# A change to a kernel

A Trainium2 kernel in raw Bass. Each change is traced through the code before it is run; then its result is given, and at the end why.

## The inputs

The reference program's inputs, by name, type and shape:

~~~text
L0_attn_x: float32 [8, 1024, 512]
L0_attn_Wq: float32 [512, 512]
L0_attn_bq: float32 [512]
L0_attn_Wk: float32 [512, 512]
L0_attn_bk: float32 [512]
L0_attn_Wv: float32 [512, 512]
L0_attn_bv: float32 [512]
L0_attn_Wo: float32 [512, 512]
L0_attn_bo: float32 [512]
L0_ffn_fast_b: float32 [16, 16]
L0_ffn_w_fc: float32 [2048, 512]
L0_ffn_w_proj: float32 [512, 2048]
L0_ffn_u: float32 [2048, 16]
L0_ffn_v: float32 [16, 512]
L0_ffn_gate: float32 []
~~~

## The kernel

This version passes the check below. Parts that the changes do not touch are left out, as marked.

~~~python
from contextlib import ExitStack
import concourse.bass as bass
from concourse import mybir
P = 128
BATCH, SEQ, D = 8, 1024, 512
HEADS, HD = 16, 32
HIDDEN, RANK = 2048, 16
WINDOW = 256
STEP = 256
TILES = STEP // P
PER_SEQ = SEQ // STEP
NSTEP = BATCH * PER_SEQ
KD = D // P
KH = HIDDEN // P
GROUP = P // HD
NGROUP = HEADS // GROUP
SLOTS = NGROUP * TILES * GROUP
# ... lines 18 to 20 left out
ST = 3 * HD
# ... lines 22 to 24 left out
LR = 6 * RANK
EXP_LN_SET = "natural_log_exp_and_others"
EPS = 1e-5
XS = 2.0 ** 11
NEG = -1e38
F32, F16, BF16, U32 = mybir.dt.float32, mybir.dt.float16, mybir.dt.bfloat16, mybir.dt.uint32
ALU, ACT, AX = mybir.AluOpType, mybir.ActivationFunctionType, mybir.AxisListType
A_STATS, A_NORM, A_SPLIT = {36: 0, 45: 1}, {38: 0, 47: 1}, {48: 0, 52: 1}
QK_SLOT = {27: (0, 0), 29: (0, 1), 31: (1, 0), 33: (1, 1), 39: (2, 0), 41: (2, 1), 47: (3, 0), 49: (3, 1)}
V_SLOT = {35: (0, 0), 37: (0, 1), 43: (1, 0), 45: (1, 1)}
# ... lines 35 to 42 left out
FF1_SLOT = {42 + 2 * m: m for m in range(8)}
# ... lines 44 to 54 stand in the diff
def need(eng, sem, value):
    if isinstance(value, int) and value <= 0:
        return
    eng.wait_ge(sem, value)
# ... lines 59 to 63 left out
class Iteration:
    def __init__(self, t, p):
        self.t, self.p = t, p
    def has(self, k):
        return not isinstance(self.t, int) or 0 <= self.t + k < NSTEP
    def step(self, k):
        return self.t + k, (self.p + k) % PER_SEQ
# ... lines 71 to 81 stand in the diff
        yield entry
def lagged(it, slot, lag):
    j = slot - lag
    back = 0 if j >= 0 else 1
# ... lines 86 to 89 left out
    hg, half, r = i // (2 * GROUP), i // GROUP % 2, i % GROUP
# ... lines 91 to 106 left out
def steps(nc, A, W, out):
    with ExitStack() as ctx:
        def sb(name, shape, dt):
            return ctx.enter_context(nc.sbuf_tensor(name, shape, dt))
        def bank(name):
            return ctx.enter_context(nc.psum_tensor(name, [P, 512], F32))
        def sem(name):
            return ctx.enter_context(nc.semaphore(name))
        xa = sb("xa", [P, TILES, D], F32)
        xs = sb("xs", [P, 2, D], F16)
        xT = sb("xT", [P, 2, KD, STEP], F16)
        qk32 = sb("qk32", [P, 2, STEP], F32)
        qkp = sb("qkp", [P, NGROUP, 2, 2, STEP], F16)
        QK3 = W["QK3"]
        Q3, K3 = QK3[:, :, 0, :], QK3[:, :, 1:, :].rearrange("p h b n -> p h (b n)")
        V = sb("V", [P, SEQ // P, D], F32)
        NSM, NPT = 3, 12
# ... lines 124 to 132 left out
        PT = sb("PT", [P, NPT, 3, P], F32)
        OT = sb("OT", [P, 2, NGROUP, STEP], F16)
        yb = sb("yb", [P, TILES, D], F32)
        x1 = sb("x1", [P, 2, TILES, D], F32)
        x2T = sb("x2T", [P, 2, KD, STEP], F16)
# ... lines 138 to 143 left out
        lnmv = sb("lnmv", [P, 4, 2], F32)
        lnve = sb("lnve", [P, 4, 1], F32)
        lnrs = sb("lnrs", [P, 4, 2], F32)
        Sb = [bank("S0"), bank("S1")]
# ... lines 148 to 160 stand in the diff
        u_stack = V[:, 4:6].rearrange("p c d -> p (c d)").bitcast(BF16).rearrange("p (m c) -> p m c", m=KH)
# ... lines 162 to 167 left out
        u_in, u_sc, u_r, u_part, vp, vsq = carve(
            x1[:].rearrange("p a i d -> p (a i d)"), (KH * RANK, KH * RANK, KH * RANK, 3 * KH * RANK // 2, KD * LR, KD * RANK))
# ... lines 170 to 187 stand in the diff
            S_full S_done S_exp lse_done isum_done shift_cd shift_a shift_b parts_hi parts_done shift_in shift_done
# ... lines 189 to 192 left out
        M = {n: sem(n) for n in names}
        NA = 6
# ... lines 195 to 203 left out
        def _(sp):
            def load_x(t, i):
# ... lines 206 to 218 stand in the diff
                if not isinstance(t, int):
                    split, used = sp.to_reg(split), sp.to_reg(used)
                sp.wait_ge(W["consts"], 1)
                sp.wait_ge(M["b_xl"], split)
                need(sp, M["F_full1"], used)
                sp.dma_start(x2T[:, :, :, i * P:(i + 1) * P].rearrange("p a k n -> p (a k) n"),
# ... lines 225 to 255 stand in the diff
                sp.dma_start(W["bo"][:], A["bo"].rearrange("(a d) -> a d", a=1).to_broadcast([P, D])).then_inc(M["small1"], 16)
                sp.dma_start(u_in, A["u"].rearrange("(m p) r -> p m r", p=P)).then_inc(M["small1"], 16)
                sp.dma_start(v_in, A["v"]).then_inc(M["small1"], 16)
# ... lines 259 to 270 stand in the diff
                if not isinstance(t, int):
                    made, used = sp.to_reg(made), sp.to_reg(used)
                sp.wait_ge(W["consts"], 1)
# ... lines 274 to 276 left out
            def stack(t, p, hg):
                ring = 1 + p % (RING // STEP)
                used = tiles_through(t - 1, (p - 1) % PER_SEQ, hg)
                if not isinstance(used, int):
                    used = sp.to_reg(used)
                sp.wait_ge(M["qk_hi_done"], t * NGROUP + hg + 1)
                sp.wait_ge(M["qk_lo_done"], t * NGROUP + hg + 1)
                need(sp, M["T_full"], used)
                for r in range(GROUP):
                    pieces = qkp[r * HD:(r + 1) * HD, hg].rearrange("p w a n -> p (w a) n")
                    for term, (qpart, kpart) in enumerate(((0, 0), (0, 1), (1, 0))):
                        kplace = 2 + kpart
                        sp.dma_start(QK3[term * HD:(term + 1) * HD, hg * GROUP + r, 0:ring + 1:ring],
                                     pieces[:, qpart:kplace + 1:kplace - qpart]).then_inc(M[f"stacked{hg}"], 16)
            def body(it):
                for s in range(SLOTS):
                    ok, t, p, j = lagged(it, s, LAG_SHIFT)
                    if ok and j % 8 == 7:
# ... lines 295 to 308 stand in the diff
                            sp.wait_ge(M["u_ready"], 1)
                            sp.dma_start(W["u"][:].rearrange("p (m n) -> p m n", m=KH),
                                         u_stack.rearrange("p m c -> p (m c)"),
                                         transpose=True).then_inc(M["u_turned"], 16)
                    for t, p, i in due(it, B_SPLIT, s, 2, -1):
                        if t == 0:
                            sp.wait_ge(M["f_turned0"], FFN_TURNS)
# ... lines 316 to 322 stand in the diff
                            sp.dma_start(xrow(out, t, i), yc[:, i, :]).then_inc(M[f"stored{i}"], 16)
# ... lines 324 to 333 left out
        def _(pe):
            def turn_columns(k, cols):
                pe.wait_ge(M["col_max"], k + 1)
                need(pe, M["max_read"], k)
                for j, c in enumerate(cols):
                    mm = pe.transpose(Fb[0][:, j * P:(j + 1) * P], c.to_broadcast([P, P]), idf)
                mm.then_inc(M["turned_max"], 1)
            def weights():
# ... lines 342 to 347 stand in the diff
                for k in range(KD):
                    mm = pe.matmul(Fb[0][:, k * LR:(k + 1) * LR], v_in[:, k * P:(k + 1) * P], fb6, start=True, stop=True)
                mm.then_inc(M["vp_full"], 1)
# ... lines 351 to 406 left out
            def product3(outp, a, b):
                n = 0
                for pa, pb in ((0, 0), (0, 1), (1, 0)):
                    for k in range(KD):
                        mm = pe.matmul(outp, a(pa, k), b(pb, k), start=(n == 0), stop=(n == 3 * KD - 1),
                                       skip_group_check=True)
                        n += 1
                return mm
# ... lines 415 to 451 stand in the diff
                if t == 0:
# ... lines 453 to 458 left out
            def hidden(t, m):
# ... lines 460 to 466 left out
                for half in range(2):
                    mc = 2 * m + half
# ... lines 469 to 475 stand in the diff
                if m == 0:
# ... lines 477 to 498 left out
            def body(it):
                for s in range(SLOTS):
# ... lines 501 to 503 left out
                    for k in prologue(it, CONST_SLOT, s, 1):
                        if k == 0:
# ... lines 506 to 513 stand in the diff
                    if ok and i % 8 == 7:
# ... lines 515 to 523 stand in the diff
                    for t, p, _ in due(it, Z_SLOT, s, 0, -1):
# ... lines 525 to 535 left out
        def _(act):
            c_score, c_q, c_k = (act.alloc_register(n) for n in ("c_score", "c_q", "c_k"))
            def weight_hi(w):
                act.wait_ge(M["w_scale"], w + 1)
                act.activation(w_split[w][:, :, 0, :], w_raw[w].rearrange("p (c i) -> p c i", c=KD), ACT.Identity,
# ... lines 541 to 564 stand in the diff
                s, c0 = (s1, 4 * n) if n < 4 else (s2p, 4 * (n - 4))
                ins = act.activation(f_junk[:, q * D:(q + 1) * D], f_raw[n][:, q * D:(q + 1) * D], ACT.Abs,
                                     accum_out=s[:, c0 + q:c0 + q + 1])
                if q == 3:
                    ins.then_inc(M["f_sums"], 1)
# ... lines 570 to 584 left out
            def exponentials_transposed(t, p, i):
                hg, half, r, n = tile_of(p, i)
# ... lines 587 to 594 stand in the diff
                               bias=1.0, scale=c_score).then_inc(M["T_exp"], 1)
# ... lines 596 to 609 stand in the diff
                act.wait_ge(M["A_full"], t * NA + QK_POS[hg] + 1)
                need(act, M["qk_hi_done"], t * NGROUP + hg)
# ... lines 612 to 643 left out
            def body(it):
                for s in range(SLOTS):
# ... lines 646 to 655 left out
# ... lines 656 to 673 stand in the diff
# ... lines 674 to 682 left out
        def _(v):
# ... lines 684 to 705 left out
            def weight_lo(w):
                v.wait_ge(M["w_hi"], w + 1)
                v.scalar_tensor_tensor(w_split[w][:, :, 1, :], w_raw[w].rearrange("p (c i) -> p c i", c=KD),
                                       sW[:, w:w + 1], w_split[w][:, :, 0, :], ALU.mult,
                                       ALU.subtract).then_inc(M["w_lo"], 1)
# ... lines 711 to 724 left out
            def value_consts():
                c = W["c"]
                then(v.scalar_tensor_tensor(bnd[:, 6:7], redA[:, 4:5], 1.01 * D, redA[:, 5:6], ALU.mult, ALU.add))
                inverse_powers(6, 7)
                v.scalar_tensor_tensor(c[:, 2:3], inv[:, 6:7], 2.0 ** 14 / XS, p2[:, 2:3], ALU.mult, ALU.mult)
                then(v.tensor_scalar(W["bv"][:], W["bv"][:], inv[:, 6:7], 2.0 ** 14, ALU.mult, ALU.mult))
            def value_max():
                v.wait_ge(M["small1"], 6 * 16)
                v.tensor_reduce(red[:, 5:6], W["bv"][:], AX.X, ALU.max, apply_absolute_value=True)
                weight_max(2, 4).then_inc(M["col_max"], 1)
            def value_scale():
# ... lines 736 to 742 stand in the diff
                v.tensor_reduce(red[:, 7:8], usq, AX.X, ALU.max)
                weight_max(3, 6).then_inc(M["col_max"], 1)
                then(v.tensor_copy(fb6.rearrange("p (g r) -> p g r", g=6),
                                   fbT.rearrange("p (g r) -> p g r", g=1).to_broadcast([RANK, 6, RANK])), "fb6_done")
            def output_scale():
                read_columns(3, redA[:, 6:8], 0, 2, ALU.max).then_inc(M["max_read"], 1)
                v.wait_ge(M["max_read"], 4)
# ... lines 750 to 788 stand in the diff
                if q == 3:
                    ins.then_inc(M["f_tern"], 1)
# ... lines 791 to 797 left out
                    v.tensor_reduce(vss[:, 0:1], vsq, AX.XY, ALU.add).then_inc(M["col_max"], 1)
# ... lines 799 to 839 left out
                    v.tensor_copy(W["s2"][:], Fb[0][:, :]).then_inc(M["s2_done"], 1)
# ... lines 841 to 858 left out
            def ln_stats(k, row, x, n):
                v.bn_stats(lnst[:, row, :], x).then_inc(M[k + "_st"], 1)
                settled_wait(v, W["consts"], M[k + "_st"], n + 1)
                v.bn_aggr(lnmv[:, row, :], lnst[:, row, :]).then_inc(M[k + "_mv"], 1)
# ... lines 863 to 876 stand in the diff
                v.tensor_tensor(split_of(t, i)[:, 1, :], xa[:, i, :], split_of(t, i)[:, 0, :], ALU.subtract).then_inc(M["a_xl"], 1)
            def v_evacuate(t, p, i):
                v.wait_ge(M["A_full"], t * NA + V_POS[i] + 1)
# ... lines 880 to 887 left out
                v.tensor_copy(qkp[:, hg, :, 0], qk32[:]).then_inc(M["qk_hi_done"], 1)
# ... lines 889 to 935 left out
                v.tensor_tensor(yc[:, i, :], Fb[i][:, :], W["s2"][:], ALU.mult).then_inc(M[f"F_free{i}"], 1)
# ... lines 937 to 946 left out
            def body(it):
                for s in range(SLOTS):
# ... lines 949 to 959 stand in the diff
                    for t, p, (i, half) in due(it, WO_SLOT, s, 1, -1):
                        if half == 1:
# ... lines 962 to 965 left out
# ... lines 966 to 972 stand in the diff
# ... lines 973 to 980 left out
                    for t, p, (i, piece) in due(it, FF2_SLOT, s, 2, -1):
# ... lines 982 to 991 stand in the diff
# ... lines 992 to 995 left out
                    for t, p, (i, piece) in due(it, FF2_SLOT, s, 4, -1):
                        if piece == FF2_PIECES - 1:
# ... lines 998 to 1009 stand in the diff
                        for n in prologue(it, PIECE_SLOT, s, 5 + q):
# ... lines 1011 to 1016 left out
        def _(g):
            def rstd(k, row, n):
# ... lines 1019 to 1034 stand in the diff
                g.memset(pow_ex, 0.5).then_inc(M["pool_ready"], 1)
# ... lines 1036 to 1041 stand in the diff
                g.affine_select(out=m2, in_=m2, compare_op=ALU.is_ge, fill=NEG, base=0,
# ... lines 1043 to 1053 left out
                for h in range(HEADS):
                    r = h % GROUP
                    last = g.tensor_copy(QK3[ST:P, h, 1:, :].rearrange("p b n -> p (b n)"),
                                         W["ksel"][ST:P, r:r + 1].to_broadcast([P - ST, RING]))
# ... lines 1058 to 1064 stand in the diff
                grp = nmax[:, hg % 2, :].rearrange("p (a r) -> p a r", a=TILES)
# ... lines 1066 to 1082 left out
                settled_wait(g, W["consts"], M["T_exp"], tiles_before(t, p) + n + 1)
# ... lines 1084 to 1107 left out
            def body(it):
                for s in range(SLOTS):
# ... lines 1110 to 1112 left out
                    ok, t, p, i = lagged(it, s, LAG_MASK)
# ... lines 1114 to 1124 stand in the diff
                            g.tensor_tensor(pow_out, pow_in, pow_ex, ALU.pow).then_inc(M["pow_done"], 1)
                    for t, p, (i, half) in due(it, WO_SLOT, s, 3, -1):
# ... lines 1127 to 1130 left out
                    for t, p, (i, piece) in due(it, FF2_SLOT, s, 3, -1):
                        if piece == FF2_PIECES - 1:
# ... lines 1133 to 1139 stand in the diff
                        first_residual(t, p, i)
# ... lines 1141 to 1145 left out
def build(nc, A, out):
    with ExitStack() as ctx:
# ... lines 1148 to 1155 stand in the diff
            "bo": sb("bo_rows", [P, D], F32), "bv": sb("bv_rows", [P, D], F32),
            "s2": sb("s2_rows", [P, D], F32),
            "mask": sb("mask", [P, WIN], F32),
            "nhalf": sb("nhalf", [P, 1], F32), "zsel": sb("zsel", [P, 2], F32),
            "c": sb("scales", [P, 14], F32), "c1": sb("c1", [P, KH], F32),
            "bqs": sb("bqs", [P, 2, KD], F32),
            "QK3": sb("QK3", [P, HEADS, 1 + RING // STEP, STEP], F16),
            "ksel": sb("ksel", [P, GROUP], F32),
            "consts": ctx.enter_context(nc.semaphore("consts_ready")),
        }
        steps(nc, A, W, out)
def kernel(**inputs):
# ... lines 1168 to 1171 left out
    arrays, A = {}, {}
    for name, a in inputs.items():
# ... lines 1174 to 1180 left out
        A[short] = nc.dram_tensor(f"in_{short}", a.shape, mybir.dt.from_np(a.dtype), kind="ExternalInput").ap()
# ... lines 1182 to 1185 left out
~~~

## The check

Each version is built for the chip and then run in the instruction-level simulator with its race detector on. The run must end, and the outputs must be finite and agree with the reference within bounds. A version can fail by a data race, a semaphore race, a deadlock, NaN or inf, wrong values, a read of memory that it has not written, or a refusal by the build. The simulator fills memory that was never written with NaN and refuses most reads of bytes that still belong to an earlier tile.

## Change 1, to the kernel above

~~~diff
--- before.py
+++ after.py
@@ -44,11 +44,16 @@
 FF2_PIECES = 4
 FF2_SLOT = {57: (0, 0), 58: (0, 1), 60: (0, 2), 62: (0, 3), 64: (1, 0), 66: (1, 1), 68: (1, 2), 72: (1, 3)}
 PIECES = 8
-WEIGHT_SLOT = {24: 2, 44: 3}
-PIECE_SLOT = {50 + 8 * n: n for n in range(PIECES)}
-PIECE_LOAD = {34: 2, 50: 3, 64: 4, 72: 5, 96: 6, 104: 7}
+QK_SECOND = {64 - 32: (0, 0), 65 - 32: (0, 1), 67 - 32: (1, 0), 68 - 32: (1, 1), 73 - 32: (2, 0), 74 - 32: (2, 1), 47: (3, 0), 49: (3, 1)}
+V_SECOND = {38: (0, 0), 39: (0, 1), 44: (1, 0), 45: (1, 1)}
+FIRST_STACK = {35: 0, 48: 2, 75: 3}
+FIRST_STACK_ACT = {40: 1}
+WO_TURN = {66: 0, 68: 1, 70: 2, 72: 3}
+PIECE_SLOT = {31: 0, 35: 1, 43: 2, 64: 3, 72: 4, 80: 5, 88: 6, 96: 7}
+PIECE_TURN = {40: 0, 47: 1, 58: 2, 76: 3, 84: 4, 92: 5, 100: 6, 106: 7}
+PIECE_LOAD = {36: 4, 74: 5, 78: 6, 90: 7}
 CONST_SLOT = {82: 0, 85: 1, 87: 2, 88: 3, 89: 4, 90: 5, 112: 6, 114: 7}
-FFN_TURNS = 2 * 4 * 16 + 2 * 16
+FFN_TURNS = PIECES // 2 * 16
 BEGIN, DRAIN = -2, 3
 LAG_EXP, LAG_PARTS, LAG_SHIFT, LAG_PLACE = 1, 2, 3, 5
 LAG_T, LAG_TEXP, LAG_MASK, LAG_PV, LAG_OT_HI, LAG_OT_LO = 12, 13, 14, 16, 17, 18
@@ -71,11 +76,13 @@
 def run_iterations(eng, body):
     for t in range(BEGIN, NSTEP + DRAIN):
         body(Iteration(t, t % PER_SEQ))
-def due(it, table, slot, lag, base):
+def due(it, table, slot, lag, base, second=None):
     for back in range(3):
-        entry = table.get(slot - lag + back * SLOTS)
-        if entry is not None and it.has(base - back):
-            yield (*it.step(base - back), entry)
+        if it.has(base - back):
+            t, p = it.step(base - back)
+            entry = (second if second and t == 1 else table).get(slot - lag + back * SLOTS)
+            if entry is not None:
+                yield t, p, entry
 def prologue(it, table, slot, lag):
     entry = table.get((it.t - BEGIN) * SLOTS + slot - lag)
     if entry is not None:
@@ -148,13 +155,16 @@
         Tb, Ob = bank("Tb"), bank("Ob")
         Fb = [bank("F0"), bank("F1")]
         Ab, Cb = bank("Ab"), bank("Cb")
-        w_raw = [W[t][:].rearrange("p a b -> p (a b)").bitcast(F32)[:, h * 4 * D:(h + 1) * 4 * D]
-                 for t in ("t1", "t2") for h in range(2)]
+        t1w = W["t1"][:].rearrange("p m k n -> p (m k n)").bitcast(F32)
+        t2w = W["t2"][:].rearrange("p a b -> p (a b)").bitcast(F32)
+        w_raw = [b[:, h * 4 * D:(h + 1) * 4 * D] for b in (t1w, t2w) for h in range(2)]
         r2w = r2[:].rearrange("p a m n -> p (a m n)")
-        PTw = PT[:].rearrange("p t b n -> p (t b n)").bitcast(F16)
-        w_split = [b[:, h * 8 * D:(h + 1) * 8 * D].rearrange("p (c a i) -> p c a i", c=KD, a=2)
-                   for b in (r2w, PTw) for h in range(2)]
-        f_raw = [w_raw[n] if n in (2, 3) else r2w.bitcast(F32)[:, n % 2 * 4 * D:(n % 2 + 1) * 4 * D] for n in range(PIECES)]
+        PTw = PT[:].rearrange("p t b n -> p (t b n)")
+        w_split = [b.rearrange("p (c a i) -> p c a i", c=KD, a=2)
+                   for b in (r2w[:, 0:8 * D], r2w[:, 8 * D:16 * D],
+                             V[:, 0:4].rearrange("p c d -> p (c d)").bitcast(F16), r2w[:, 0:8 * D])]
+        r2_raw = [r2w.bitcast(F32)[:, h * 4 * D:(h + 1) * 4 * D] for h in range(2)]
+        f_raw = [PTw[:, 0:4 * D], PTw[:, 4 * D:8 * D], r2_raw[1], w_raw[2], w_raw[3], r2_raw[0], r2_raw[1], r2_raw[0]]
         f_junk = V[:, 6:8].rearrange("p c d -> p (c d)").bitcast(F16)
         f_below = r32[:].rearrange("p a n -> p (a n)").bitcast(F16)
         f_tern = [sq32[:].rearrange("p a n -> p (a n)").bitcast(F16), x2T[:].rearrange("p a k n -> p (a k n)")]
@@ -170,18 +180,21 @@
         u_in, u_sc, u_r = (b.rearrange("p (m r) -> p m r", m=KH) for b in (u_in, u_sc, u_r))
         u_part = u_part.bitcast(BF16).rearrange("p (g m r) -> p g m r", g=3, m=KH)
         vp, vsq = vp.rearrange("p (k c) -> p k c", k=KD), vsq.rearrange("p (k c) -> p k c", k=KD)
-        (v_in, idf, fbT, fb6, bqk, gate, red, redA, bnd, p2, inv, vss, pow_in, pow_ex, pow_out, g23, usq, s1, s2p, s2,
+        (v_in, idf, idh, fbT, fb6, bqk, gate, red, redA, bnd, p2, inv, vss, pow_in, pow_ex, pow_out, g23, usq, s1, s2p, s2,
          h1, h2, fac, s2c, sW) = carve(
-            yb[:].rearrange("p i d -> p (i d)"), (D, P, RANK, LR, 2 * KD, 1, 9, 9, 9, 9, 9, 2, 2, 2, 2, 2, KH, KH, 4 * KD,
+            yb[:].rearrange("p i d -> p (i d)"), (D, P, P // 2, RANK, LR, 2 * KD, 1, 9, 9, 9, 9, 9, 2, 2, 2, 2, 2, KH, KH, 4 * KD,
                                                   KD, 2 * KH, 2 * KD, KH, KD, 4))
         v_in, fbT, fb6 = v_in[0:RANK], fbT[0:RANK], fb6[0:RANK]
+        idh = idh.bitcast(F16)
         bqk = bqk.rearrange("p (w c) -> p w c", w=2)
         h1, h2 = h1.rearrange("p (s m) -> p s m", s=2), h2.rearrange("p (s m) -> p s m", s=2)
         xs_first = V[:, 4].bitcast(F16).rearrange("p (a d) -> p a d", a=2)
         def split_of(t, i):
-            return xs_first if t == 0 and i else xs
-        names = """w_in0 w_in1 w_in2 w_in3 small0 small1 x_bias pool_ready key_rows w_hi w_lo w_scale col_max turned_max
-            max_read qk_consts attn_consts w_turned0 w_turned1 w_turned2 w_turned3 f_in0 f_in1 f_in2 f_in3 f_sums f_half f_below f_tern f_turned0
+            return xs_first if t < 2 and i else xs
+        def turned_of(t):
+            return OT if t == 1 else xT
+        names = """w_in0 w_in1 w_in2 w_in3 small0 small1 x_bias pool_ready key_rows w_hi w_lo w_scale w_block w_back col_max turned_max
+            max_read qk_consts attn_consts w_turned0 w_turned2 f_in0 f_in1 f_in2 f_in3 f_sums f_below f_tern f_turned0
             f_turned1 dve_step fb6_done vp_full pow_in_done pow_done s2_ready s2_full s2_done u_ready u_turned
             xa_in0 xa_in1 a_st a_mv a_ve a_rs a_xn a_xh a_xl xT_in0 xT_in1 x2T_in0 x2T_in1
             A_full A_free  qk_hi_done qk_lo_done stacked0 stacked1 stacked2 stacked3
@@ -206,13 +219,11 @@
                 need(sp, M["a_xl"], (t - 1) * TILES + i + 1)
                 sp.dma_start(xa[:, i, :], xrow(A["x"], t, i)).then_inc(M[f"xa_in{i}"], 16)
             def turn_x(t, i):
-                split, used = t * TILES + i + 1, t * NA
-                if not isinstance(t, int):
-                    split, used = sp.to_reg(split), sp.to_reg(used)
                 sp.wait_ge(W["consts"], 1)
-                sp.wait_ge(M["a_xl"], split)
-                need(sp, M["A_full"], used)
-                sp.dma_start(xT[:, :, :, i * P:(i + 1) * P].rearrange("p a k n -> p (a k) n"),
+                sp.wait_ge(M["a_xl"], t * TILES + i + 1)
+                if t > 1:
+                    sp.wait_ge(M["A_full"], t * NA)
+                sp.dma_start(turned_of(t)[:, :, :, i * P:(i + 1) * P].rearrange("p a k n -> p (a k) n"),
                              split_of(t, i).rearrange("p a d -> p (a d)"), transpose=True).then_inc(M[f"xT_in{i}"], 16)
             def turn_x2(t, i):
                 split, used = t * TILES + i + 1, t * NF - 1
@@ -225,31 +236,38 @@
                              xs[:].rearrange("p a d -> p (a d)"), transpose=True).then_inc(M[f"x2T_in{i}"], 16)
             def turn_weight(w):
                 sp.wait_ge(M["w_lo"], w + 1)
-                for c in range(KD):
-                    sp.dma_start(W["w"][:, w, :, :, c * P:(c + 1) * P].rearrange("p a k n -> p (a k) n"),
-                                 w_split[w][:, c].rearrange("p a i -> p (a i)"),
+                for c in (0, 2):
+                    sp.dma_start(W["w"][:, w, c:c + 2].rearrange("p c a k n -> p (c a k) n"),
+                                 w_split[w][:, c:c + 2].rearrange("p c a i -> p (c a i)"),
                                  transpose=True).then_inc(M[f"w_turned{w}"], 16)
+            def load_piece(n):
+                if n == 2:
+                    sp.wait_ge(M["w_block"], KD)
+                elif n in (3, 4):
+                    sp.wait_ge(M["w_lo"], n)
+                elif n == 5:
+                    sp.wait_ge(M["w_block"], 2 * KD)
+                elif n > 5:
+                    sp.wait_ge(M["f_tern"], 3 if n == 6 else 6)
+                src = (A["w_fc"].rearrange("(m p) i -> p m i", p=P)[:, 4 * n:4 * n + 4, :] if n < 4 else
+                       A["w_proj"].rearrange("(c p) (m i) -> p c m i", p=P, m=4)[:, n - 4])
+                sp.dma_start(f_raw[n].rearrange("p (m i) -> p m i", m=4), src).then_inc(M[f"f_in{n % 4}"], 16)
             def turn_piece(n):
                 sp.wait_ge(M["f_tern"], n + 1)
-                if n < 4:
-                    for m in range(4):
-                        sp.dma_start(W["t1"][:, :, (4 * n + m) * P:(4 * n + m + 1) * P],
-                                     f_tern[n % 2][:, m * D:(m + 1) * D],
-                                     transpose=True).then_inc(M[f"f_turned{n % 2}"], 16)
-                else:
-                    sp.dma_start(W["t2"][:, :, (n - 4) * P:(n - 3) * P], f_tern[n % 2],
-                                 transpose=True).then_inc(M[f"f_turned{n % 2}"], 16)
+                dst = (W["t1"][:, 4 * n:4 * n + 4].rearrange("p m k n -> p (m k) n") if n < 4 else
+                       W["t2"][:, :, (n - 4) * P:(n - 3) * P])
+                sp.dma_start(dst, f_tern[n % 2], transpose=True).then_inc(M[f"f_turned{n % 2}"], 16)
             def weights():
                 raw = [A[n].rearrange("(c p) i -> p c i", p=P) for n in ("Wq", "Wk", "Wv", "Wo")]
                 def load_weight(w):
                     sp.dma_start(w_raw[w].rearrange("p (c i) -> p c i", c=KD), raw[w]).then_inc(M[f"w_in{w}"], 16)
+                for i in range(TILES):
+                    load_x(0, i)
                 load_weight(0)
                 load_weight(1)
                 with nc.allow_non_contiguous_dma(reason="512 words"):
                     for k, name in enumerate(("bq", "bk")):
                         sp.dma_start(bqk[:, k, :], A[name].rearrange("(c p) -> p c", p=P)).then_inc(M["small0"], 16)
-                for i in range(TILES):
-                    load_x(0, i)
                 load_weight(2)
                 load_weight(3)
                 sp.dma_start(W["bv"][:], A["bv"].rearrange("(a d) -> a d", a=1).to_broadcast([P, D])).then_inc(M["small1"], 16)
@@ -259,12 +277,20 @@
                 with nc.allow_non_contiguous_dma(reason="256 words"):
                     sp.dma_start(fbT, A["fast_b"].rearrange("a r -> r a")).then_inc(M["small1"], 16)
                 sp.dma_start(gate, A["gate"].rearrange("(a b) -> a b", a=1).to_broadcast([P, 1])).then_inc(M["small1"], 16)
+                for i in range(TILES):
+                    turn_x(0, i)
+                for i in range(TILES):
+                    load_x(1, i)
                 turn_weight(0)
-                turn_weight(1)
-                for i in range(TILES):
-                    turn_x(0, i)
-                for i in range(TILES):
-                    load_x(1, i)
+                load_piece(0)
+                load_piece(1)
+                turn_weight(2)
+                load_piece(2)
+                load_piece(3)
+                for i in range(TILES):
+                    turn_x(1, i)
+                for i in range(TILES):
+                    load_x(2, i)
             def turn_shift(t, hg):
                 n = t * NGROUP + hg
                 made, used = n + 1, n
@@ -295,14 +321,16 @@
                         turn_shift(t, j // 8)
                     for t, p, _ in due(it, X_SLOT, s, 0, 3):
                         for i in range(TILES):
-                            if t > 1:
+                            if t > 2:
                                 load_x(t, i)
                     for t, p, i in due(it, A_SPLIT, s, 2, 3):
-                        if t > 0:
+                        if t > 1:
                             turn_x(t, i)
-                    for w in prologue(it, WEIGHT_SLOT, s, 4):
-                        turn_weight(w)
-                    for n in prologue(it, PIECE_SLOT, s, 11):
+                    for hg in prologue(it, FIRST_STACK, s, 0):
+                        stack(0, 0, hg)
+                    for n in prologue(it, PIECE_LOAD, s, 0):
+                        load_piece(n)
+                    for n in prologue(it, PIECE_TURN, s, 0):
                         turn_piece(n)
                     for k in prologue(it, CONST_SLOT, s, 1):
                         if k == 5:
@@ -316,7 +344,8 @@
                             sp.wait_ge(M["f_turned1"], FFN_TURNS)
                         turn_x2(t, i)
                     for t, p, hg in due(it, STACK_SLOT, s, 0, 1):
-                        stack(t, p, hg)
+                        if t > 0:
+                            stack(t, p, hg)
                     for t, p, (i, piece) in due(it, FF2_SLOT, s, 6, -1):
                         if piece == FF2_PIECES - 1:
                             sp.wait_ge(M["c_out"], t * TILES + i + 1)
@@ -342,6 +371,18 @@
                 pe.wait_ge(M["pool_ready"], 2)
                 turn_columns(0, [red[:, 0:1]])
                 turn_columns(1, [red[:, c:c + 1] for c in range(1, 4)])
+                turn_columns(2, [red[:, c:c + 1] for c in range(4, 6)])
+                pe.wait_ge(M["pool_ready"], 3)
+                for c, b in enumerate((Tb, Ob, Cb, Fb[1])):
+                    turn_block(1, c, b)
+                turn_columns(3, [red[:, c:c + 1] for c in range(6, 8)])
+            def turn_block(w, c, b):
+                pe.wait_ge(M["w_lo"], w + 1)
+                for a in range(2):
+                    for k in range(KD):
+                        mm = pe.transpose(b[:, :].bitcast(F16)[:, (a * KD + k) * P:(a * KD + k + 1) * P],
+                                          w_split[w][:, c, a, k * P:(k + 1) * P], idh)
+                mm.then_inc(M["w_block"], 1)
             def low_rank_weights():
                 pe.wait_ge(M["fb6_done"], 1)
                 pe.wait_ge(M["max_read"], 4)
@@ -415,37 +456,42 @@
             def values(t, i, half):
                 if half == 0:
                     if t == 0:
-                        pe.wait_ge(M["w_turned2"], KD * 16)
+                        pe.wait_ge(M["w_turned2"], 32)
                     need(pe, M["A_free"], t * NA + V_POS[i])
                     pe.wait_ge(M[f"xT_in{i}"], (t + 1) * 16)
                 cols = slice(half * D // 2, (half + 1) * D // 2)
-                mm = product3(Ab[:, cols], lambda a, k: xT[:, a, k, i * P:(i + 1) * P],
-                              lambda a, k: W["w"][:, 2, a, k, cols])
+                mm = product3(Ab[:, cols].rearrange("p (c n) -> p c n", c=2),
+                              lambda a, k: turned_of(t)[:, a, k, i * P:(i + 1) * P],
+                              lambda a, k: W["w"][:, 2, 2 * half:2 * half + 2, a, k, :])
                 if half == 1:
                     mm.then_inc(M["A_full"], 1)
             def queries_keys(t, hg, w):
-                if t == 0:
-                    pe.wait_ge(M[f"w_turned{w}"], KD * 16)
+                if t == 0 and hg == 0:
+                    if w == 0:
+                        pe.wait_ge(M["w_turned0"], 32)
+                    else:
+                        pe.wait_ge(M["w_back"], KD)
                 if w == 0:
                     need(pe, M["A_free"], t * NA + QK_POS[hg])
                     pe.wait_ge(M["xT_in0"], (t + 1) * 16)
                     pe.wait_ge(M["xT_in1"], (t + 1) * 16)
                 mm = product3(Ab[:, w * STEP:(w + 1) * STEP],
-                              lambda a, k: W["w"][:, w, a, k, hg * P:(hg + 1) * P],
-                              lambda a, k: xT[:, a, k, :])
+                              lambda a, k: W["w"][:, w, hg, a, k, :],
+                              lambda a, k: turned_of(t)[:, a, k, :])
                 if w == 1:
                     mm.then_inc(M["A_full"], 1)
             def out_projection(t, i, half):
                 if half == 0:
                     if t == 0:
-                        pe.wait_ge(M["w_turned3"], KD * 16)
+                        pe.wait_ge(M["w_back"], 2 * KD)
                     need(pe, M["z_r1"], t)
                     need(pe, M["C_free"], t * TILES + i)
                 pe.wait_ge(M["OT_hi"], (t + 1) * NGROUP)
                 pe.wait_ge(M["OT_lo"], (t + 1) * NGROUP)
                 cols = slice(half * D // 2, (half + 1) * D // 2)
-                mm = product3(Cb[:, cols], lambda a, k: OT[:, a, k, i * P:(i + 1) * P],
-                              lambda a, k: W["w"][:, 3, a, k, cols])
+                mm = product3(Cb[:, cols].rearrange("p (c n) -> p c n", c=2),
+                              lambda a, k: OT[:, a, k, i * P:(i + 1) * P],
+                              lambda a, k: W["w"][:, 3, 2 * half:2 * half + 2, a, k, :])
                 if half == 1:
                     mm.then_inc(M["C_full"], 1)
             def low_rank(t):
@@ -469,7 +515,7 @@
                     for k in range(KD):
                         for part in range(2):
                             pe.matmul(Fb[b][:, half * STEP:(half + 1) * STEP],
-                                      W["t1"][:, k, mc * P:(mc + 1) * P], x2T[:, part, k, :],
+                                      W["t1"][:, mc, k, :], x2T[:, part, k, :],
                                       start=(half == 0 and k == 0 and part == 0), stop=False,
                                       skip_group_check=True)
             def hidden_low_rank(t, m):
@@ -506,8 +552,10 @@
                             turn_columns(4, [red[:, 8:9], vss[:, 0:1]])
                         if k == 6:
                             output_scales()
-                    for w in prologue(it, WEIGHT_SLOT, s, 1):
-                        turn_columns(w, [red[:, c:c + 1] for c in range(2 * w, 2 * w + 2)])
+                    for c in prologue(it, WO_TURN, s, 0):
+                        if c > 1:
+                            pe.wait_ge(M["w_back"], KD + c - 1)
+                        turn_block(3, c, (Cb, Fb[1])[c % 2])
                     if it.has(0):
                         scores(it.t, it.p, s)
                     ok, t, p, i = lagged(it, s, LAG_PV)
@@ -515,9 +563,9 @@
                         weighted_values(t, p, i // 8)
                     for t, p, m in due(it, FF1_SLOT, s, 1, -1):
                         hidden_low_rank(t, m)
-                    for t, p, (i, half) in due(it, V_SLOT, s, 0, 2):
+                    for t, p, (i, half) in due(it, V_SLOT, s, 0, 2, V_SECOND):
                         values(t, i, half)
-                    for t, p, (hg, w) in due(it, QK_SLOT, s, 0, 2):
+                    for t, p, (hg, w) in due(it, QK_SLOT, s, 0, 2, QK_SECOND):
                         queries_keys(t, hg, w)
                     for t, p, (i, half) in due(it, WO_SLOT, s, 0, -1):
                         out_projection(t, i, half)
@@ -541,24 +589,33 @@
                                scale=sW[:, w:w + 1]).then_inc(M["w_hi"], 1)
             def weights():
                 act.preload_act_table_set(EXP_LN_SET)
+                for i in range(TILES):
+                    a_hi(0, i)
                 weight_hi(0)
                 weight_hi(1)
-                for i in range(TILES):
-                    a_hi(0, i)
-                for n in range(2):
-                    act.wait_ge(M[f"w_turned{n}"], KD * 16)
-                    load_piece(n)
+                weight_hi(2)
+                for c, b in enumerate((Tb, Ob, Cb, Fb[1])):
+                    take_block(1, c, b)
+                for i in range(TILES):
+                    a_hi(1, i)
+                act.wait_ge(M["w_turned0"], 32)
+                weight_hi(3)
                 act.wait_ge(M["qk_consts"], 1)
                 for reg, col in ((c_score, 12), (c_q, 0), (c_k, 1)):
                     act.reg_load(reg, W["c"][0:1, col:col + 1].bitcast(U32))
-            def load_piece(n):
-                if n in (2, 3):
-                    act.wait_ge(M["w_lo"], n + 1)
-                elif n >= 4:
-                    act.wait_ge(M["f_tern"], n - 3 if n < 6 else n - 1)
-                src = (A["w_fc"].rearrange("(m p) i -> p m i", p=P)[:, 4 * n:4 * n + 4, :] if n < 4 else
-                       A["w_proj"].rearrange("(c p) (m i) -> p c m i", p=P, m=4)[:, n - 4])
-                act.dma_start(f_raw[n].rearrange("p (m i) -> p m i", m=4), src).then_inc(M[f"f_in{n % 4}"], 16)
+            def take_block(w, c, b):
+                act.wait_ge(M["w_block"], (w // 2) * KD + c + 1)
+                act.activation(W["w"][:, w, c].rearrange("p a k n -> p (a k n)"), b[:, :].bitcast(F16),
+                               ACT.Copy).then_inc(M["w_back"], 1)
+            def stack_first(hg):
+                act.wait_ge(M["qk_hi_done"], hg + 1)
+                act.wait_ge(M["qk_lo_done"], hg + 1)
+                for r in range(GROUP):
+                    pieces = qkp[r * HD:(r + 1) * HD, hg].rearrange("p w a n -> p (w a) n")
+                    for term, (qpart, kpart) in enumerate(((0, 0), (0, 1), (1, 0))):
+                        kplace = 2 + kpart
+                        act.dma_start(QK3[term * HD:(term + 1) * HD, hg * GROUP + r, 0:2],
+                                      pieces[:, qpart:kplace + 1:kplace - qpart]).then_inc(M[f"stacked{hg}"], 16)
             def piece_sums(n, q):
                 act.wait_ge(M[f"f_in{n % 4}"], 16 * (n // 4 + 1))
                 need(act, M["f_sums"], n)
@@ -587,8 +644,7 @@
                 act.wait_ge(M["T_full"], tiles_before(t, p) + n + 1)
                 tile = tiles_before(t, p) + n
                 if tile == 0:
-                    act.wait_ge(M["w_turned2"], KD * 16)
-                    act.wait_ge(M["w_turned3"], KD * 16)
+                    act.wait_ge(M["f_tern"], 2)
                 if tile >= NPT:
                     act.wait_ge(M["PV_done"], group_of(tile - NPT) + 1)
                 act.activation(PT[:, tile % NPT].rearrange("p b n -> p (b n)"), Tb[:, 0:WIN], ACT.Exp,
@@ -596,14 +652,18 @@
             def out_hi(t, p, hg):
                 act.wait_ge(M["PV_done"], t * NGROUP + hg + 1)
                 need(act, M["C_full"], (t - 1) * NC + 2)
+                if t == 0 and hg == 0:
+                    act.wait_ge(M["A_full"], 2 * NA)
                 act.activation(OT[:, 0, hg, :], Ob[:, 0:STEP], ACT.Copy).then_inc(M["OT_hi"], 1)
             def a_hi(t, i):
                 act.wait_ge(M["a_xn"], t * TILES + i + 1)
-                if i == 0:
+                if t < 2:
+                    need(act, M[f"xT_in{i}"], t * 16)
+                elif i == 0:
                     need(act, M["x2T_in1"], (t - 3) * 16)
-                    if t == 1:
-                        act.wait_ge(M["xT_in0"], 16)
-                elif t:
+                    if t == 2:
+                        act.wait_ge(M["xT_in0"], t * 16)
+                else:
                     act.wait_ge(M["xT_in0"], (t + 1) * 16)
                 act.activation(split_of(t, i)[:, 0, :], xa[:, i, :], ACT.Copy).then_inc(M["a_xh"], 1)
             def qk_bias(t, hg):
@@ -656,18 +716,18 @@
                     for t, p, m in due(it, FF1_SLOT, s, 3, -1):
                         square_hi(t, m)
                     for t, p, i in due(it, A_SPLIT, s, 0, 3):
-                        if t > 0:
+                        if t > 1:
                             a_hi(t, i)
-                    for w in prologue(it, WEIGHT_SLOT, s, 2):
-                        weight_hi(w)
-                    for n in prologue(it, PIECE_LOAD, s, 0):
-                        load_piece(n)
+                    for c in prologue(it, WO_TURN, s, 1):
+                        take_block(3, c, (Cb, Fb[1])[c % 2])
+                    for hg in prologue(it, FIRST_STACK_ACT, s, 0):
+                        stack_first(hg)
                     for q in range(4):
                         for n in prologue(it, PIECE_SLOT, s, q):
                             piece_sums(n, q)
                     for t, p, i in due(it, B_SPLIT, s, 0, -1):
                         b_hi(t, i)
-                    for t, p, (hg, w) in due(it, QK_SLOT, s, 1, 2):
+                    for t, p, (hg, w) in due(it, QK_SLOT, s, 1, 2, QK_SECOND):
                         if w == 1:
                             qk_bias(t, hg)
                     ok, t, p, i = lagged(it, s, LAG_OT_HI)
@@ -736,7 +796,6 @@
                 read_columns(2, redA[:, 4:6], 0, 2, ALU.max).then_inc(M["max_read"], 1)
                 v.wait_ge(M["max_read"], 3)
                 weight_scale(2, 4)
-                value_consts()
             def output_max():
                 then(v.tensor_tensor(u_sc, u_in, u_in, ALU.mult))
                 then(v.tensor_reduce(usq, u_sc, AX.X, ALU.add))
@@ -750,39 +809,53 @@
                 weight_scale(3, 6)
                 then(v.scalar_tensor_tensor(W["c"][:, 4:5], p2[:, 6:7], 2.0 ** -14, p2[:, 3:4], ALU.mult, ALU.mult))
             def weights():
-                v.wait_ge(M["pool_ready"], 3)
+                for i in range(TILES):
+                    a_stats(0, i)
+                for i in range(TILES):
+                    a_norm(0, i)
                 weight_max(0, 0).then_inc(M["col_max"], 1)
                 read_columns(0, redA[:, 0:1], 0, 1, ALU.max).then_inc(M["max_read"], 1)
                 v.wait_ge(M["max_read"], 1)
                 weight_scale(0, 0)
+                for i in range(TILES):
+                    a_lo(0, i)
                 v.wait_ge(M["small0"], 32)
                 v.tensor_reduce(red[:, 2:4], bqk, AX.X, ALU.max, apply_absolute_value=True)
                 weight_max(1, 1).then_inc(M["col_max"], 1)
+                weight_lo(0)
                 read_columns(1, redA[:, 1:4], 0, 3, ALU.max).then_inc(M["max_read"], 1)
                 v.wait_ge(M["max_read"], 2)
                 weight_scale(1, 1)
-                a_stats(0, 0)
-                weight_lo(0)
-                a_norm(0, 0)
-                a_stats(0, 1)
+                value_max()
                 weight_lo(1)
-                a_norm(0, 1)
-                for i in range(TILES):
-                    a_lo(0, i)
+                value_scale()
+                for i in range(TILES):
+                    a_stats(1, i)
                 query_key_consts()
+                value_consts()
+                for i in range(TILES):
+                    a_norm(1, i)
+                weight_lo(2)
+                output_max()
+                for i in range(TILES):
+                    a_lo(1, i)
+                output_scale()
+                weight_lo(3)
+                v.wait_ge(M["pool_ready"], 4)
             def thresholds(n):
                 s, h, w, c0 = (s1, h1, 4, 4 * n) if n < 4 else (s2, h2, 1, n - 4)
                 v.wait_ge(M["f_sums"], n + 1)
                 if n >= 4:
                     then(v.tensor_reduce(s2[:, c0:c0 + 1], s2p[:, 4 * c0:4 * c0 + 4], AX.X, ALU.add))
                 then(v.tensor_scalar(s[:, c0:c0 + w], s[:, c0:c0 + w], w / (4.0 * D), EPS, ALU.mult, ALU.max))
-                v.tensor_scalar(h[:, 0, c0:c0 + w], s[:, c0:c0 + w], -0.5, None, ALU.mult).then_inc(M["f_half"], 1)
+                v.tensor_scalar(h[:, 0, c0:c0 + w], s[:, c0:c0 + w], -0.5, None, ALU.mult)
                 then(v.tensor_scalar(h[:, 1, c0:c0 + w], s[:, c0:c0 + w], 0.5, None, ALU.mult))
             def ternary(n, q):
                 if n >= 2 and q == 0:
-                    k = n // 2
-                    v.wait_ge(M[f"f_turned{n % 2}"], 64 * min(k, 2) + 16 * max(k - 2, 0))
+                    v.wait_ge(M[f"f_turned{n % 2}"], n // 2 * 16)
                 cols, h, c = slice(q * D, (q + 1) * D), h1 if n < 4 else h2, 4 * n + q if n < 4 else n - 4
+                v.tensor_scalar(f_below[:, cols], f_raw[n][:, cols], h[:, 0, c:c + 1], None,
+                                ALU.is_lt).then_inc(M["f_below"], 1)
                 v.wait_ge(M["f_below"], 4 * n + q + 1)
                 ins = v.scalar_tensor_tensor(f_tern[n % 2][:, cols], f_raw[n][:, cols], h[:, 1, c:c + 1],
                                              f_below[:, cols], ALU.is_gt, ALU.subtract)
@@ -863,14 +936,16 @@
                 v.wait_ge(M[k + "_mv"], n + 1)
             def a_stats(t, i):
                 n = t * TILES + i
+                row = i if t < 2 else 0
                 v.wait_ge(M[f"xa_in{i}"], (t + 1) * 16)
-                ln_stats("a", 0, xa[:, i, :], n)
-                v.tensor_scalar(lnve[:, 0, :], lnmv[:, 0, 1:2], EPS, XS ** -2, ALU.add,
+                ln_stats("a", row, xa[:, i, :], n)
+                v.tensor_scalar(lnve[:, row, :], lnmv[:, row, 1:2], EPS, XS ** -2, ALU.add,
                                 ALU.mult).then_inc(M["a_ve"], 1)
             def a_norm(t, i):
                 n = t * TILES + i
+                row = i if t < 2 else 0
                 v.wait_ge(M["a_rs"], n + 1)
-                v.tensor_scalar(xa[:, i, :], xa[:, i, :], lnmv[:, 0, 0:1], lnrs[:, 0, 0:1], ALU.subtract,
+                v.tensor_scalar(xa[:, i, :], xa[:, i, :], lnmv[:, row, 0:1], lnrs[:, row, 0:1], ALU.subtract,
                                 ALU.mult).then_inc(M["a_xn"], 1)
             def a_lo(t, i):
                 v.wait_ge(M["a_xh"], t * TILES + i + 1)
@@ -949,11 +1024,11 @@
                     ok, t, p, j = lagged(it, s, LAG_PLACE)
                     if ok and j % 8 == 7:
                         place_shift(t, p, j // 8)
-                    for t, p, (i, half) in due(it, V_SLOT, s, 1, 2):
+                    for t, p, (i, half) in due(it, V_SLOT, s, 1, 2, V_SECOND):
                         if half == 1:
                             v_evacuate(t, p, i)
                     for t, p, i in due(it, A_SPLIT, s, 1, 3):
-                        if t > 0:
+                        if t > 1:
                             a_lo(t, i)
                     for t, p, i in due(it, B_SPLIT, s, 1, -1):
                         b_lo(t, i)
@@ -966,7 +1041,7 @@
                     ok, t, p, i = lagged(it, s, LAG_OT_LO)
                     if ok and i % 8 == 7:
                         out_lo(t, i // 8)
-                    for t, p, (hg, w) in due(it, QK_SLOT, s, 2, 2):
+                    for t, p, (hg, w) in due(it, QK_SLOT, s, 2, 2, QK_SECOND):
                         if w == 1:
                             qk_hi(t, hg)
                     for t, p, _ in due(it, Z_SLOT, s, 2, -1):
@@ -982,10 +1057,10 @@
                         if piece == FF2_PIECES - 1:
                             c_stats(t, i)
                     for t, p, i in due(it, A_NORM, s, 0, 3):
-                        if t > 0:
+                        if t > 1:
                             a_norm(t, i)
                     for t, p, i in due(it, A_STATS, s, 0, 3):
-                        if t > 0:
+                        if t > 1:
                             a_stats(t, i)
                     for t, p, i in due(it, Y_NORM, s, 0, -1):
                         y_norm(t, i)
@@ -998,12 +1073,6 @@
                             c_norm(t, i)
                     if it.has(0):
                         masked_scores(it.t, it.p, s)
-                    for w in prologue(it, WEIGHT_SLOT, s, 0):
-                        value_max() if w == 2 else output_max()
-                    for w in prologue(it, WEIGHT_SLOT, s, 1):
-                        value_scale() if w == 2 else output_scale()
-                    for w in prologue(it, WEIGHT_SLOT, s, 3):
-                        weight_lo(w)
                     for n in prologue(it, PIECE_SLOT, s, 4):
                         thresholds(n)
                     for q in range(4):
@@ -1019,16 +1088,10 @@
                 g.wait_ge(M[k + "_ve"], n + 1)
                 g.tensor_tensor(lnrs[:, row, 0:1], lnve[:, row, :], W["nhalf"][:], ALU.pow).then_inc(M[k + "_rs"], 1)
             zero = g.to_reg(0.0)
-            def below(n, q):
-                cols, h, c = slice(q * D, (q + 1) * D), h1 if n < 4 else h2, 4 * n + q if n < 4 else n - 4
-                g.wait_ge(M["f_half"], n + 1)
-                need(g, M["f_tern"], n)
-                g.tensor_scalar(f_below[:, cols], f_raw[n][:, cols], h[:, 0, c:c + 1], None,
-                                ALU.is_lt).then_inc(M["f_below"], 1)
             def weights():
+                g.memset(W["nhalf"][:], -0.5).then_inc(W["consts"], 1)
                 g.memset(idf, 0.0)
                 g.memset(W["mask"][:], 0.0)
-                g.memset(W["nhalf"][:], -0.5).then_inc(W["consts"], 1)
                 g.memset(W["zsel"][:], -1.0)
                 g.memset(W["ksel"][:], 0.0)
                 g.memset(parts[:], 0.0)
@@ -1036,6 +1099,10 @@
                 g.wait_ge(M["pool_ready"], 1)
                 g.affine_select(out=idf, in_=idf, compare_op=ALU.not_equal, fill=1.0, base=0,
                                 pattern=[[-1, P]], channel_multiplier=1).then_inc(M["pool_ready"], 1)
+                g.wait_ge(M["pool_ready"], 2)
+                g.tensor_copy(idh, idf).then_inc(M["pool_ready"], 1)
+                for i in range(TILES):
+                    rstd("a", i, i)
                 m0, m2 = W["mask"][:, 0:P], W["mask"][:, WIN - P:WIN]
                 g.affine_select(out=m0, in_=m0, compare_op=ALU.is_gt, fill=NEG, base=0,
                                 pattern=[[1, P]], channel_multiplier=-1)
@@ -1058,7 +1125,7 @@
                 last.then_inc(M["key_rows"], 1)
                 g.wait_ge(M["key_rows"], 3)
                 for i in range(TILES):
-                    rstd("a", 0, i)
+                    rstd("a", i, TILES + i)
                 g.wait_ge(M["qk_consts"], 1)
             def shift_parts(t, hg):
                 n = t * NGROUP + hg
@@ -1114,11 +1181,8 @@
                     if ok and tile_of(p, i):
                         mask_tile(t, p, i)
                     for t, p, i in due(it, A_STATS, s, 1, 3):
-                        if t > 0:
+                        if t > 1:
                             rstd("a", 0, t * TILES + i)
-                    for q in range(4):
-                        for n in prologue(it, PIECE_SLOT, s, 4 + q):
-                            below(n, q)
                     for k in prologue(it, CONST_SLOT, s, 1):
                         if k == 1:
                             g.wait_ge(M["pow_in_done"], 1)
@@ -1133,7 +1197,7 @@
                             rstd("c", 3, t * TILES + i)
                     for t, p, m in due(it, FF1_SLOT, s, 3, -1):
                         square(t, m)
-                    for t, p, (hg, w) in due(it, QK_SLOT, s, 3, 2):
+                    for t, p, (hg, w) in due(it, QK_SLOT, s, 3, 2, QK_SECOND):
                         if w == 1:
                             qk_lo(t, hg)
                     for t, p, i in due(it, Y_NORM, s, 1, -1):
@@ -1148,8 +1212,8 @@
         def sb(name, shape, dt):
             return ctx.enter_context(nc.sbuf_tensor(name, shape, dt))
         W = {
-            "w": sb("w_attn", [P, 4, 2, KD, D], F16),
-            "t1": sb("t1", [P, KD, HIDDEN], F16),
+            "w": sb("w_attn", [P, 4, KD, 2, KD, P], F16),
+            "t1": sb("t1", [P, KH, KD, P], F16),
             "t2": sb("t2", [P, KH, D], F16),
             "u": sb("u_T", [P, HIDDEN], BF16),
             "v": sb("v_T", [P, 2, KD, LR], F16),
~~~

### Trace

1. Hunks in order.
- Tables: new QK_SECOND, V_SECOND, FIRST_STACK, FIRST_STACK_ACT, WO_TURN, PIECE_TURN; new PIECE_SLOT and PIECE_LOAD; FFN_TURNS becomes 64.
- `due`: picks a second table for t == 1.
- Buffers: w_raw in t1/t2; w_split in r2w, r2w, V[0:4], r2w; f_raw in PT, r2 and t2; idh carved from yb; OT takes step 1's turned x.
- Semaphores: w_block and w_back added; f_half, w_turned1 and w_turned3 removed.
- SP: load order, transposes in pairs of blocks, `load_piece` moved here from the ACT queue.
- PE: `turn_block` into Tb, Ob, Cb, F1; new weight layout.
- ACT: `take_block`, `stack_first`, changed waits in `a_hi` and `out_hi`.
- DVE: prologue reordered, `below` folded into `ternary`, rows by i for t < 2.
- Pool: idh, early rstd, `below` removed.
- build: shapes of w and t1.

2. Slots. SLOTS = 4*2*4 = 32. For t = 1, key 32 gives back = 1 and iteration 0, slot 0; key 49 is iteration 0, slot 17. The Ab order in QK_SECOND and V_SECOND is qk0, qk1, v0, qk2, v1, qk3, the same as in the old tables, so positions in A_full agree. With lag 3, key 49 falls at slot 20, still back = 1. The lookup is consistent.

3. Space in yb: 512+128+64+16+96+8+1 = 825; five nines make 870; five twos 880; 16+16+16+4 gives 932; 32+8+16+4+4 gives 996 words, against 1024. It fits. PT holds 12*3*128 = 4608 words and f_raw[0..1] take 4096.

4. Does OT lose step 1's x too early? `out_hi` at t = 0, hg = 0 runs at iteration 0, slot 24 and waits `A_full` 12. The last step-1 product is at slot 17, ahead of it on PE, and itself does not need OT_hi. Neither corruption nor a cycle results.

5. Is xs or xs_first overwritten while a transpose reads it? `a_hi(1, i)` waits `xT_in{i}` 16, `a_hi(2, 0)` waits 32, `a_hi(2, 1)` waits 48. For t = 3, i = 0 the printed waits are empty, but ACT's `qk_bias(2, 0)` at iteration 0, slot 30 already waited for an A_full whose PE product waited `xT_in0` and `xT_in1` at 48. Ordered. turn_x(2, i) waits A_full 12 before touching xT.

6. Reused weight scratch. weight_hi(3) overwrites w_split[0] after `act.wait_ge(M["w_turned0"], 32)`, two DMAs of 16. load_piece(2) into r2's upper half waits w_block 4, all four W_k blocks. load_piece(5) into the lower half waits 8. Loads 6 and 7 wait f_tern 3 and 6, the earlier users of the same halves. Pieces 3 and 4 wait w_lo 3 and 4. The first PT tile waits f_tern 2. All byte hazards are covered.

7. PSUM. turn_block writes 8*128 fp16 = 2048 bytes, one bank, in aligned pairs; the Trainium skill's PSUM page says a 2-byte transpose places each element properly there. take_block waits w_block c+1, then 4+c+1. For Wo, c = 2 and 3 reuse Cb and F1 after w_back 5 and 6. For c = 0 and 1, PE had already waited w_back 4 in `queries_keys(0, 0, 1)`. Layouts match: block c, part a, k on both paths.

8. Prologue deadlock? DVE value_max gives col_max 3; PE turns columns; value_scale releases weight_hi(2); then w_lo 2 feeds the W_k blocks, ACT takes them, a_hi(1) needs a_xn, which needs Pool's rstd 2 and 3 after key_rows. weight_hi(3) needs only SP's turn_weight(0), issued earlier. No ring appears. pool_ready rises to 4 with the added idh; DVE's wait follows. The left-out Pool lines 1043 to 1053 cannot be checked.

9. Is the removed `below` replaced? DVE writes f_below, increments, and waits 4n+q+1 before the read. For n = 0, ternaries run at slots 36 to 39, n = 1 at 40 to 43. In order. The removed Pool wait on f_tern is replaced by DVE's own sequence.

10. Stacks. hg 0's qk_lo is at 32 and the stack at 35; hg 1 at 36 against ACT's 40; hg 2 at 44 against 48; hg 3 at 52 against 75, needed by scores at iteration 0, slot 24. For p = 0, ring = 1, so `0:2` equals the general slice.

11. Shared load semaphores. `load_piece(n)` increments `f_in{n % 4}`, and ACT waits `16 * (n // 4 + 1)`. Pieces 0 and 4 share f_in0. Before, load_piece(4) stood at slot 64 on ACT, after ACT itself had waited for piece 0 at 50, and also waited f_tern 1. Now it is on SP at slot 36, with only `sp.wait_ge(M["w_lo"], n)` at 4. Piece 0 is first awaited by `piece_sums(0, 0)` on ACT at slot 31.

12. Does any SP wait before slot 36 imply that piece 0 landed? The prologue waits (a_xl, w_lo, w_block) come from work ahead of the loop bodies. At slot 35 `stack(0, 0, 0)` waits qk_hi_done 1 and qk_lo_done 1. qk_hi(0, 0) runs on DVE at slot 31 after ACT's qk_bias at slot 30, which precedes ACT's f_in0 wait at 31. turn_piece(0), whose f_tern 1 would give the order, is at slot 40, after the load. DVE's weight_lo(3) follows weight_hi(3), before ACT's body. load_x and turn_x in the body start at t > 2 and t > 1, iteration 0. So nothing orders load 4 behind piece 0's completion.

13. Consequence: both DMAs may be in flight on f_in0, and the wait for 16 can be met by a mix. The Trainium skill's DMA page states exactly this hazard: a later DMA's early engine completions fill the count, and DMAs on one queue complete in no fixed order. f_in1 (load 5 at 74 after turn_piece(1)), f_in2 (f_tern 3) and f_in3 (f_tern 6) are ordered; only f_in0 is not.

14. Weighing: no other fault stands in the printed lines. The missing order is static, though in real timing piece 0 probably lands well before slot 36, so values would likely be right and only a detector would object. The forecast is a semaphore race on f_in0, with some chance that the detector treats the queue as ordered and the version passes.

Verdict before the run: it fails with a semaphore race (chance of passing: 42 in 100).

### Result

The version failed with a semaphore race.

~~~text
SemaphoreRace: SP (I-113) increments semaphore 122:f_in0 from 16 to 32 and is not ordered after Activation (I-25863)'s wait for it >= 16, which can be met by SP (I-79) (incremented it to 16) and also by this update: on hardware the wait may pass after either.
~~~

## Trying a fix

Steps 11 to 13 found this fault. I-79 is SP's load of piece 0, I-113 its load of piece 4, and I-25863 the ACT wait for `f_in0` at 16. SP must see piece 0's full count before issuing piece 4; the other three pairs already have order.

~~~diff
--- before.py
+++ after.py
@@ -246,4 +246,6 @@
                 elif n in (3, 4):
                     sp.wait_ge(M["w_lo"], n)
+                    if n == 4:
+                        sp.wait_ge(M["f_in0"], 16)
                 elif n == 5:
                     sp.wait_ge(M["w_block"], 2 * KD)
~~~

The rise from 16 to 32 now comes after all sixteen counts of piece 0, the very increments that ACT's wait counts, so mixed completions cannot meet it. Piece 0's load was issued earlier on SP and depends on nothing later, so no deadlock arises. No count or buffer changes. The remaining risk is a second fault hidden by this one, in the reordered prologue, the shared PSUM banks or the left-out lines. Chance of passing: 82 in 100.

The patched version passed the check.

The pass confirms that the missing order on `f_in0` was the fault and that no other fault in this patched version stops the check; it was not run on a chip. The patch cures the race. It gives up the chance for loads 0 and 4 to be in flight together, and SP's later work waits behind it too. `sp.wait_ge(M["f_sums"], 1)` in the same place would order load 4 after ACT's wait itself.

## Why change 1 failed

The message names an increment that is not ordered after the wait that it can meet. The rule for DMA increments and a `>=` wait is that an increment that the wait did not count must be ordered after that wait, or after the increments that the wait counted. The Trainium skill's DMA page gives the reason: transfers in flight on one semaphore can mix their engine completions. Before the change, ACT issued piece 4 at slot 64, after its own wait for piece 0 at 50 and after `f_tern` 1.

The trace in hindsight. The forecast before the run was right. Steps 11 and 12 decided it, and step 13's account of the other three pairs holds on a recount.

Step 8 is false in one phrase: "weight_hi(3) needs only SP's turn_weight(0)". `weight_hi` also does `act.wait_ge(M["w_scale"], w + 1)`, here 4, which likely comes from the `weight_scale(3, 6)` in DVE's `output_scale`; the body of `weight_scale` is left out. No ring shows in the printed lines: what the DVE lines before it need from ACT stands before `weight_hi(3)` in ACT's order.

The result settles step 14's doubt: the checker does not take issue order on SP's queue as order between the completions. Step 8 also left Pool lines 1043 to 1053 unchecked; the patched version runs to its end with them.

To carry over. When a DMA moves to another engine's queue or an earlier slot and shares a completion semaphore with an earlier DMA, check that its issuer is ordered after every wait on the lower count, or after the increments that those waits count; otherwise add a wait that gives such an order, as the patch does, or give each transfer its own semaphore.
